# A change to a kernel

A Trainium2 kernel in raw Bass. Each change is traced through the code before it is run; then its result is given, and at the end why.

## The inputs

From the reference program:

~~~python
kernel_name = 'mk_hybrid_d2_jaxref_r8_3f3c28'
~~~

The reference program's inputs, by name, type and shape:

~~~text
L0_attn_a_x: float32 [4, 1024, 128]
L0_attn_a_W_in: float32 [128, 128]
L0_attn_a_b_in: float32 [128]
L0_attn_a_log_A: float32 [16, 8]
L0_attn_a_B_p: float32 [16, 8]
L0_attn_a_C_p: float32 [16, 8]
L0_attn_a_W_out: float32 [128, 128]
L0_attn_a_b_out: float32 [128]
L0_attn_a_gamma: float32 [128]
L0_attn_a_beta: float32 [128]
L0_attn_b_Wq: float32 [128, 128]
L0_attn_b_bq: float32 [128]
L0_attn_b_Wk: float32 [128, 128]
L0_attn_b_bk: float32 [128]
L0_attn_b_Wv: float32 [128, 128]
L0_attn_b_bv: float32 [128]
L0_ffn_gate: float32 [128, 8]
L0_ffn_experts_w1: float32 [8, 128, 512]
L0_ffn_experts_w2: float32 [8, 512, 128]
L0_ffn_experts_w3: float32 [8, 128, 512]
L1_attn_a_Wq: float32 [128, 128]
L1_attn_a_bq: float32 [128]
L1_attn_a_Wk: float32 [128, 128]
L1_attn_a_bk: float32 [128]
L1_attn_a_Wv: float32 [128, 128]
L1_attn_a_bv: float32 [128]
L1_attn_a_Wp: float32 [128, 128]
L1_attn_a_bp: float32 [128]
L1_attn_a_rel_bias_table: float32 [32, 16]
L1_attn_b_w_qkv: float32 [128, 3072]
L1_attn_b_w_out: float32 [1024, 128]
L1_attn_b_ln_g: float32 [128]
L1_attn_b_ln_b: float32 [128]
L1_attn_b_mem_beta: float32 [1, 16, 1, 1]
L1_ffn_w_router: float32 [128, 4]
L1_ffn_w_v: float32 [4, 128, 1024]
L1_ffn_w_proj: float32 [4, 512, 128]
~~~

## The kernel

This version passes the check below. Parts that the changes do not touch are left out, as marked.

~~~python
from contextlib import ExitStack
import concourse.bass as bass
from concourse import mybir
F32 = mybir.dt.float32
U32 = mybir.dt.uint32
I32 = mybir.dt.int32
ALU = mybir.AluOpType
ACT = mybir.ActivationFunctionType
AX_X = mybir.AxisListType.X
P = 128
BATCH, SEQ = 4, 1024
NT = BATCH * SEQ // P
CT = 4
# ... lines 14 to 16 left out
class Scope:
    def __init__(self, nc, ctx, prefix):
        self.nc, self.ctx, self.prefix, self.sems = nc, ctx, prefix, []
    def sb(self, name, shape, dt=F32):
        return self.ctx.enter_context(self.nc.sbuf_tensor(f"{self.prefix}_{name}", shape, dt))
    def ps(self, name, shape, dt=F32):
        return self.ctx.enter_context(self.nc.psum_tensor(f"{self.prefix}_{name}", shape, dt))
    def sem(self, name):
        self.sems.append(self.nc.alloc_semaphore(f"{self.prefix}_{name}"))
# ... lines 26 to 43 left out
def bc(ap, k):
    return ap.unsqueeze(1).to_broadcast([ap.shape[0], k, ap.shape[1]])
def bl(ap, n):
    return ap.unsqueeze(2).to_broadcast([ap.shape[0], ap.shape[1], n])
# ... lines 48 to 88 left out
        self.RS = s.sb("rstd", [P, NT])
        self.xn = s.sb("xn", [P, CT, P])
# ... lines 91 to 97 left out
    def dve_rows(self, c):
        for k in range(CT):
            n = c * CT + k
            last = self.nc.vector.tensor_scalar(self.xn[:, k, :], tile_of(self.g.X, n),
                                                tile_of(self.g.MV, n)[:, 0:1], self.RS[:, bass.ds(n, 1)],
                                                ALU.subtract, ALU.mult)
        return last
def dve_new_stats(nc, dve, g, raw, c, ch):
    for k in range(CT):
        last = nc.vector.bn_stats(raw[:, k, :], tile_of(g.X, c * CT + k))
    ch.link(last)
    for k in range(CT):
        last = nc.vector.bn_aggr(g.mv4[:, k, :], raw[:, k, :])
# ... lines 111 to 115 left out
        norm = Norm(nc, g, s)
# ... lines 117 to 119 left out
        rows = s.sb("rows", [P, 2, P])
# ... lines 121 to 128 left out
        loaded = s.sem("loaded")
        setup, chain, e_ready = s.sem("setup"), s.sem("chain"), s.sem("e_ready")
        consts_ready = s.sem("consts_ready")
        xn_ready, xn_turned, xt_ready = s.sem("xn_ready"), s.sem("xn_turned"), s.sem("xt_ready")
        h_ready, bh_ready, y_ready, o_ready = s.sem("h_ready"), s.sem("bh_ready"), s.sem("y_ready"), s.sem("o_ready")
# ... lines 134 to 238 left out
def expert_layer(nc, g, name, experts, top, weights, gate_w, up_of, down, result=None):
    BF, HF = mybir.dt.bfloat16, mybir.dt.float16
    IB = 4
    E = experts
    K = top * NT
    SLOTS = K + E
# ... lines 245 to 249 left out
    with ExitStack() as ctx:
        s = Scope(nc, ctx, name)
        std, rstd = s.sb("std", [P, NT]), s.sb("rstd", [P, NT])
        xn = s.sb("xn", [P, NT, P])
# ... lines 254 to 256 left out
        first = s.sb("first", [P, NT])
# ... lines 258 to 264 left out
        tiles, done, start = s.sb("tiles", [P, E]), s.sb("done", [P, E]), s.sb("start", [P, E])
# ... lines 266 to 273 left out
        sums, codes = s.sb("sums", [P, top, SLOTS]), s.sb("codes", [P, top, SLOTS])
        held, past_mid, tok, second, spare = (s.sb(n, [P, SLOTS]) for n in ("held", "past_mid", "tok", "second", "spare"))
# ... lines 276 to 284 left out
        xn_rows = nc.dram_tensor(f"{name}_x", (NT * P, P), F32).ap()
        y_rows = nc.dram_tensor(f"{name}_y", (K * P + SLOTS * P, P), F32).ap()
        ps = s.ps("ps", [P, 8, 512])
# ... lines 288 to 294 left out
        S = {n: s.sem(n) for n in names}
# ... lines 296 to 347 left out
                pool.sem_inc(S["made"], 1)
# ... lines 349 to 374 left out
                        nc.gpsimd.tensor_tensor(xc, xc, got[:, top - 1, c * CT:c * CT + CT, :], ALU.add).then_inc(S["x_ready"], 1)
# ... lines 376 to 424 left out
                def turn(c):
                    pe.wait_ge(S["xn_ready"], c + 1)
                    if c >= 4:
                        pe.wait_ge(S["xt_ready"], c - 3)
                    for k in range(CT):
                        last = nc.tensor.transpose(ps[:, c % 4, k * P:k * P + P], xn[:, c * CT + k, :], g.ident[:])
                    last.then_inc(S["xn_turned"], 1)
# ... lines 432 to 610 left out
def landmark_layer(nc, g, wq, bq, wk, bk, wv, bv):
    TB = SEQ // P
# ... lines 613 to 618 left out
        norm = Norm(nc, g, s)
# ... lines 620 to 623 left out
        nmx, sums, rs = s.sb("nmx", [P, TB, 2]), s.sb("sums", [P, TB, 2]), s.sb("rs", [P, TB, 2])
# ... lines 625 to 632 left out
        loaded, made, chain, spread = (s.sem(n) for n in ("loaded", "made", "chain", "spread"))
        xn_ready, turned, copied = s.sem("xn_ready"), s.sem("turned"), s.sem("copied")
# ... lines 635 to 637 left out
        o_ready, x_added = s.sem("o_ready"), s.sem("x_added")
# ... lines 639 to 689 left out
                def turn(b, h):
                    pe.wait_ge(xn_ready, b * 2 + h + 1)
                    pe.wait_ge(copied, b * 4 + h + 1)
                    for k in range(CT):
                        t = nc.tensor.transpose(ps_t[:, k, :], norm.xn[:, k, :], g.ident[:])
                    t.then_inc(turned, 1)
# ... lines 696 to 794 left out
def causal_layer(nc, g, wq, bq, wk, bk, wv, bv, wp, bp, table, wq_sw, bq_sw, wk_sw, bk_sw, rope, onehot):
    H, D = 16, 8
    TB = SEQ // P
    NP = 3
# ... lines 799 to 810 left out
    ROWS = G4 * TB
# ... lines 812 to 820 left out
    def walk(turn_x=idle, project=idle, split=idle, values=idle, stack=idle, top=idle, join=idle, lower=idle,
             scores=idle, products=idle, copy_y=idle, gather_y=idle, turn_y=idle, out=idle):
# ... lines 823 to 898 left out
    with ExitStack() as ctx:
# ... lines 900 to 904 left out
        cs = s.sb("cs", [P, 2, SEQ])
# ... lines 906 to 908 left out
        xn = s.sb("xn", [P, TB, P])
# ... lines 910 to 918 left out
        pt = s.sb("pt", [P, 8, CHUNK])
        ysb, yrs = s.sb("ysb", [P, 2, CHUNK]), s.sb("yrs", [P, TB, G4])
        yy = s.sb("yy", [P, TB, P])
        oT = xn[:].rearrange("p a b -> p (a b)")
# ... lines 923 to 928 left out
        ps = s.ps("ps", [P, 8, 512])
# ... lines 930 to 932 left out
        table_loaded, loaded, bias_made, bias_stored, bias_loaded = (s.sem(n) for n in ("table_loaded", "loaded", "bias_made", "bias_stored", "bias_loaded"))
# ... lines 934 to 937 left out
        xn_ready, xt_ready = s.sem("xn_ready"), s.sem("xt_ready")
# ... lines 939 to 945 left out
        st_ready, p_ready, pv_done = (s.sem(n) for n in ("st_ready", "p_ready", "pv_done"))
# ... lines 947 to 953 left out
        with nc.Block() as block:
            @block.sync
            def _(sp):
# ... lines 957 to 965 left out
                def split(b, side, part):
                    made = {0: (0, piece1), 2: (1, piece2), 3: (2, piece3)}
                    if part in made:
                        k, ready = made[part]
                        sp.wait_ge(ready, b * 2 + side + 1)
                        sp.dma_start(dram_piece[b % 2, side, k].rearrange("d h t -> h d t"), piece[:, k, :]).then_inc(pieces_stored[side], 16)
                def stack(u):
# ... lines 973 to 977 left out
                    for side in range(2):
                        for a in range(NP):
                            rows = stacks[a * NP * D:(a + 1) * NP * D, u % 3, side]
# ... lines 981 to 1002 left out
            def _(pool):
# ... lines 1004 to 1014 left out
            def _(act):
# ... lines 1016 to 1026 left out
                def split(b, side, part):
                    k = b * 2 + side
                    if part == 0:
                        act.wait_ge(full_ready, k * 2 + 2)
                        if k:
                            act.wait_ge(pieces_stored[1 - side], (k + 1) // 2 * NP * 16)
                        nc.scalar.activation(piece[:, 0, :], full[:], ACT.Copy).then_inc(piece1, 1)
                    if part == 2:
                        act.wait_ge(rest1, k + 1)
                        nc.scalar.activation(piece[:, 1, :], full[:], ACT.Copy).then_inc(piece2, 1)
# ... lines 1037 to 1068 left out
            def _(pe):
# ... lines 1070 to 1085 left out
                def project(b, side, h, n):
                    pe.wait_ge(xt_ready, b + 1)
                    claim(n)
                    for i in range(2):
                        last = nc.tensor.matmul(slot(n)[:, i, :], w[:, 2 * side + i, :], xt[:, h * CHUNK:h * CHUNK + CHUNK], start=True, stop=True)
                    last.then_inc(slot_filled, 1)
# ... lines 1092 to 1132 left out
                def products(u, bi):
                    u, bi = (u, bi - 1) if bi else (u - 1, NB - 1)
                    q4, kt = blocks[bi]
                    lo, _, hi = span(q4, kt)
# ... lines 1137 to 1171 left out
            def _(dve):
# ... lines 1173 to 1189 left out
                def project(b, side, h, n):
                    k = b * 4 + side * 2 + h
                    tt = slice(h * CHUNK, h * CHUNK + CHUNK)
                    dve.wait_ge(slot_filled, n + 1)
                    for i in range(2):
                        last = nc.vector.scalar_tensor_tensor(rot[:, i], slot(n)[:, i, :], bcol[:, 2 * side + i:2 * side + i + 1], cs[:, i, tt], ALU.add, ALU.mult)
                    last.then_inc(slot_free[n % 2], 1)
                    dve.wait_ge(slot_free[n % 2], n // 2 + 1)
                    if h == 0 and k:
                        dve.wait_ge(piece3, k // 2)
                    nc.vector.tensor_tensor(full[:, tt], rot[:, 0], rot[:, 1], ALU.add).then_inc(full_ready, 1)
                    dve.wait_ge(full_ready, k + 1)
                def split(b, side, part):
                    k = b * 2 + side
                    if part == 1:
                        dve.wait_ge(piece1, k + 1)
                        nc.vector.tensor_tensor(full[:], full[:], piece[:, 0, :], ALU.subtract).then_inc(rest1, 1)
                    if part == 3:
                        dve.wait_ge(piece2, k + 1)
                        dve.wait_ge(rest1, k + 1)
                        nc.vector.tensor_tensor(piece[:, 2, :], full[:], piece[:, 1, :], ALU.subtract).then_inc(piece3, 1)
# ... lines 1211 to 1238 left out
                def lower(u, n):
# ... lines 1240 to 1242 left out
                    turned = slot_row(n)[0:ROWS, 0:P]
# ... lines 1244 to 1249 left out
                def gather_y(u, n):
# ... lines 1251 to 1254 left out
                    turned = slot_row(n).rearrange("p (t j d) -> p t j d", t=TB, j=G4)
# ... lines 1256 to 1260 left out
                def out(b, n):
                    dve.wait_ge(slot_filled, n + 1)
                    xb = g.X[:, b * TB:b * TB + TB, :]
# ... lines 1264 to 1266 left out
                    for k in range(TB):
                        last = nc.vector.bn_stats(raw[:, k, :], g.X[:, b * TB + k, :])
# ... lines 1269 to 1271 left out
                    ch.link(last)
                    ch.link(nc.vector.tensor_copy(g.MV[:, b * TB:b * TB + TB, :], mv8[:]))
                walk(turn_x=turn_x, project=project, split=split, top=top, values=values, join=join, lower=lower, gather_y=gather_y, out=out)
        s.clear()
def memory_layer(nc, g, wq, wk, wv, w_out, ln_g, ln_b, mem_beta, rope):
    H, D, SEG = 16, 64, 32
    W = SEQ // SEG
    QH = 4
    NQ = H // QH
    PB = QH // 2
# ... lines 1282 to 1288 stand in the diff
        w2 = s.sb("w2", [P, 2, H // 2, P])
        wv_s = s.sb("wv", [P, H * D])
        wo = s.sb("wo", [P, H // 2, P])
        lncol = s.sb("lncol", [P, 2])
# ... lines 1293 to 1328 stand in the diff
            return ap.rearrange("p (e k) d -> p e k d", e=2)
        def over(ap, n):
            return ap.rearrange("p (e k) -> p e k", e=2).unsqueeze(3).to_broadcast([P, 2, PB, n])
        def sorted_heads(ap):
# ... lines 1333 to 1372 stand in the diff
                for b in range(BATCH):
                    pool.wait_ge(S["made"], b + 1)
                    nc.gpsimd.affine_select(out=mask[32 * b:32 * b + 32], in_=mask[32 * b:32 * b + 32], compare_op=ALU.is_ge, fill=-1.0e30,
                                            base=0, pattern=[[0, PB], [-1, SEG]], channel_multiplier=1).then_inc(S["made"], 1)
                pool.wait_ge(S["made"], 5)
                nc.gpsimd.memset(mem[:], 0.0).then_inc(S["made"], 1)
                pool.wait_ge(S["made"], 6)
                nc.gpsimd.memset(mem[:, :, :, :, D:E1], 1.0e-6).then_inc(S["made"], 1)
                pool.wait_ge(S["made"], 7)
                nc.gpsimd.memset(uu[:, :, :, D:E1], 1.0).then_inc(S["made"], 1)
                pool.wait_ge(S["made"], 8)
                nc.gpsimd.memset(own[:], 0.0).then_inc(S["made"], 1)
                for b in range(BATCH):
# ... lines 1386 to 1495 stand in the diff
                            for b in range(BATCH):
                                tok = slice(SEG * b, SEG * b + SEG)
# ... lines 1498 to 1546 stand in the diff
                dve.wait_ge(S["g_ready"], 1)
                dve.wait_ge(S["made"], 13)
# ... lines 1549 to 1576 stand in the diff
                    nc.vector.scalar_tensor_tensor(s1[:].rearrange("p (e k) t -> p e (k t)", e=2), score_view, SCALE, bc(mask[:].rearrange("p k t -> p (k t)"), 2),
                                                   ALU.mult, ALU.add).then_inc(S["s1_ready"], 1)
                    nc.vector.reciprocal(rd[:].rearrange("p (e k) -> p e k", e=2), prev_view[:, :, :, D]).then_inc(S["rd_ready"], 1)
                    dve.wait_ge(S["s1_ready"], j + 1)
                    nc.vector.tensor_reduce(nm[:], s1[:], AX_X, ALU.max, negate=True).then_inc(S["nm_ready"], 1)
                    dve.wait_ge(S["rd_ready"], j + 1)
                    nc.vector.tensor_tensor(pairs(u1[:]), prev_view[:, :, :, 0:D], over(rd[:], D), ALU.mult).then_inc(S["u1_ready"], 1)
                    nc.vector.scalar_tensor_tensor(dn[:].rearrange("p (e k) -> p e k", e=2), num_view[:, :, :, D], 1.0e-6,
# ... lines 1585 to 1621 stand in the diff
                        for b in range(BATCH):
                            last = nc.vector.bn_aggr(mvb[:, b, :], raw[:, b, :])
                        x_chain.link(last)
# ... lines 1625 to 1631 stand in the diff
def build(nc, a, out):
    with ExitStack() as ctx:
        s = Scope(nc, ctx, "g")
        g = Globals()
        g.X = s.sb("x", [P, NT, P])
        g.MV, g.mv4 = s.sb("mv", [P, NT, 2]), s.sb("mv4", [P, CT, 2])
        g.ident, g.ones = s.sb("ident", [P, P]), s.sb("ones", [P, P])
        g.eps, g.iota8 = s.sb("eps", [P, 1]), s.sb("iota8", [P, 8])
        g.stored = s.sem("stored")
        E0, E1 = a["L0_ffn_gate"].shape[1], a["L1_ffn_w_router"].shape[1]
        first_weights, later_weights = ctx.enter_context(ExitStack()), ctx.enter_context(ExitStack())
        s0 = Scope(nc, first_weights, "w0")
        w13, w2 = s0.sb("w13", [P, E0, 1024]), s0.sb("w2", [P, E0, 4, P])
        gate = s0.sb("gate", [P, E0])
        g.weights_loaded = s.sem("weights_loaded")
        def load_weights(sp):
            for dst, src in ((gate[:], a["L0_ffn_gate"]), (w13[:, :, 0:512], a["L0_ffn_experts_w1"].rearrange("e h i -> h e i")),
                             (w13[:, :, 512:1024], a["L0_ffn_experts_w3"].rearrange("e h i -> h e i")),
                             (w2[:], a["L0_ffn_experts_w2"].rearrange("e (b i) h -> i e b h", i=P))):
# ... lines 1651 to 1653 left out
        def load_later_weights():
# ... lines 1655 to 1657 left out
            with nc.Block() as block:
                @block.sync
                def _(sp):
# ... lines 1661 to 1685 left out
def shape_constants():
    import math
    import numpy as np
    T, D = 1024, 8
# ... lines 1690 to 1692 left out
    rope = np.stack([np.tile(np.concatenate([cos, cos]), (16, 1)), np.tile(np.concatenate([-sin, sin]), (16, 1))], 1)
# ... lines 1694 to 1738 left out
~~~

## The check

Each version is built for the chip and then run in the instruction-level simulator with its race detector on. The run must end, and the outputs must be finite and agree with the reference within bounds. A version can fail by a data race, a semaphore race, a deadlock, NaN or inf, wrong values, a read of memory that it has not written, or a refusal by the build. The simulator fills memory that was never written with NaN and refuses most reads of bytes that still belong to an earlier tile. The race detector takes semaphore waits and drains, with what follows from them, as order. Queue order serves between TensorE's matmuls and transposes, except in the row-tile case below; on another engine it does not order a compute instruction's write after an earlier compute instruction's read, whatever the distance. It also counts as data races, when nothing orders them, two engines on one PSUM bank and 32-partition quadrant, reads included; two matmuls from different row tiles of one tiling mode into one bank and quadrant; and two Pool instructions in which different Q7 cores both read or both write the same 16 partitions, the cores being counted from each operand's start partition. A wait on an engine's compute instruction covers its earlier compute instructions. Most reads of SBUF or PSUM bytes last written under another tensor's name are refused, padding included.

## Change 1, to the kernel above

~~~diff
--- before.py
+++ after.py
@@ -1282,7 +1282,10 @@
     SCALE = D ** -0.5
     E1 = D + 1
     PR, NU, SC = 0, PB * E1, 2 * PB * E1
+    UP, OT, OUT = 4, 192, 384
     N = W * NQ
+    LEARNED = N - NQ
+    GROUP = 4 * NQ
     with ExitStack() as ctx:
         s = Scope(nc, ctx, "im")
         norm = Norm(nc, g, s)
@@ -1293,36 +1296,35 @@
         cs = s.sb("cs", [P, 2, SEG])
         mask = s.sb("mask", [P, PB, SEG])
         gate = s.sb("gate", [P, 3, H])
+        xn = s.sb("xn2", [P, 2, CT, P])
         XT = s.sb("xt_all", [P, W, BATCH * SEG])
         ee, rr = s.sb("ee", [P, 4 * P]), s.sb("rr", [P, 4 * P])
-        mates = s.sb("mates", [P, 4 * P])
-        t1, t2 = s.sb("t1", [P, 4 * P]), s.sb("t2", [P, 4 * P])
+        t1, t2, mates = s.sb("t1", [P, 4 * P]), s.sb("t2", [P, 2, 4 * P]), s.sb("mates", [P, 2, 4 * P])
         rope_qk = s.sb("rope_qk", [P, 2, 2 * PB, P])
-        el = s.sb("el", [P, 2, 2 * PB, P])
+        el = s.sb("el", [P, 3, 2 * PB, P])
         mem = s.sb("mem", [P, NQ, BATCH, PB, E1])
         lift = s.sb("lift", [P, NQ, 2, QH * D])
         u1, uu = s.sb("u1", [P, QH, D]), s.sb("uu", [P, 2, QH, E1])
         rd, dn = s.sb("rd", [P, QH]), s.sb("dn", [P, QH])
         s1 = s.sb("s1", [P, QH, SEG])
-        pe_, pt = s.sb("pe_", [P, QH, SEG]), s.sb("pt", [P, 2, QH, SEG])
+        pe_, pn, pt = s.sb("pe_", [P, QH, SEG]), s.sb("pn", [P, QH, SEG]), s.sb("pt", [P, QH, SEG])
         pt_e = s.sb("pt_e", [P, 2, QH, BATCH, SEG])
         own = s.sb("own", [P, BATCH, SEG])
-        nm, sm, rs = s.sb("nm", [P, QH]), s.sb("sm", [P, 2, QH]), s.sb("rs", [P, 2, QH])
-        m1, m2 = s.sb("m1", [P, 2, QH, D]), s.sb("m2", [P, 2, QH, D])
-        oo = s.sb("oo", [P, H * D])
-        ot = s.sb("ot", [P, H // 2, P])
+        nm, sm, rs = s.sb("nm", [P, QH]), s.sb("sm", [P, 2, QH]), s.sb("rs", [P, QH])
+        m1 = s.sb("m1", [P, 2, QH, D])
+        oT = s.sb("ot", [P, 2, H // 2, BATCH, 4, SEG])
         raw, mvb = s.sb("raw", [P, BATCH, 6]), s.sb("mvb", [P, BATCH, 2])
         ps = s.ps("ps", [P, 8, 512])
-        UP = 4
-        b_first = ps[:, 2, :]
-        b_lift, b_out, b_pv = ps[:, UP, :], ps[:, UP + 1, 0:P], ps[:, UP + 3, 0:QH * D]
+        b_qk, b_lift = ps[:, 2, :], ps[:, 3, :]
         b_up = ps[:, UP:UP + BATCH, 0:PB * E1]
-        b_turn = ps[:, UP + 1:UP + 3, :].rearrange("p a b -> p (a b)")
-        names = ("loaded", "made", "g_ready", "setup", "xn_ready", "turned", "xt_ready", "proj_ready", "lift_ready", "lifted",
-                 "er_ready", "mates_ready", "t2_ready", "ab_used", "el_ready", "rope_ready", "recalled", "rd_ready", "u1_ready", "u_ready", "s1_ready", "nm_ready",
-                 "den_ready", "dn_ready", "p_ready", "pt_ready", "m1_ready", "sums_gated", "rsum_ready", "pv_ready", "upd_ready", "m2_ready",
-                 "mem_ready", "pte_ready", "o_ready", "ot_ready", "ot_copied", "out_ready", "x_ready", "stats")
+        b_ot = ps[:, UP:UP + PB, OT:OT + P]
+        b_out = ps[:, UP:UP + BATCH, OUT:OUT + P]
+        names = ("rows_loaded", "gate_loaded", "loaded", "made", "g_ready", "setup", "xn_ready", "turned", "xt_ready", "proj_ready", "t2_ready", "mates_even", "mates_odd",
+                 "ab_used", "er_ready", "el_ready", "rope_ready", "lift_ready", "lifted", "scored", "recalled", "s1_ready", "rd_ready", "nm_ready",
+                 "u1_ready", "u_ready", "den_ready", "dn_ready", "m1_ready", "p_ready", "sums_gated", "rsum_ready", "pn_ready", "pt_ready", "pte_ready",
+                 "upd_ready", "mem_ready", "weighed", "ot_copied", "out_ready", "x_ready", "stats")
         S = {n: s.sem(n) for n in names}
+        mates_ready = (S["mates_even"], S["mates_odd"])
         def both_banks(first, width):
             return ps[:, 0:2, first:first + width]
         def pairs(ap):
@@ -1333,40 +1335,40 @@
             return ap.rearrange("p (k e) d -> p e k d", e=2)
         prev_view, num_view = (both_banks(c, PB * E1).rearrange("p e (k d) -> p e k d", k=PB) for c in (PR, NU))
         score_view = both_banks(SC, PB * SEG)
-        def b_qk(k):
-            return ps[:, 2 + k % 2, :]
+        def values_of(j):
+            return lift[:, j % NQ, 0].rearrange("p (h d) -> p h d", h=QH)
+        products = {}
+        for i in range(W // 4):
+            for n in range(8):
+                slot = GROUP * i + GROUP + 4 + 2 * n
+                if i == W // 4 - 1:
+                    slot = N + 3 if n < 4 else N + 4
+                products.setdefault(slot, []).append((i, n))
+        products_by, sums_by, added, summed = {}, {}, 0, 0
+        for k in range(-1, N + 5):
+            products_by[k] = added
+            sums_by[k] = summed
+            added += len(products.get(k, ()))
+            summed += sum(n % 4 == 3 for _, n in products.get(k, ()))
         def idle(*_):
             pass
-        def values_of(k):
-            return lift[:, k % NQ, 0].rearrange("p (h d) -> p h d", h=QH)
-        def walk(lift=idle, project=idle, learn=idle, recall=idle, weigh=idle, turn=idle, add=idle):
-            for k in range(N + 4):
-                w, slot = k // NQ, k % NQ
-                if k <= N:
-                    lift(k)
-                if k < N:
-                    project(k)
-                if 0 <= k - 2 < N:
-                    learn(k - 2)
-                if 0 <= k - 1 < N:
-                    recall(k - 1)
-                if 0 <= k - 2 < N:
-                    weigh(k - 2)
-                if slot == 2 and w:
-                    turn(w, k)
-                if slot == 3 and w:
-                    add(w, k)
         with nc.Block() as block:
             @block.sync
             def _(sp):
+                sp.dma_start(lncol[:, 0:1], ln_g.rearrange("(p a) -> p a", a=1)).then_inc(S["rows_loaded"], 16)
+                sp.dma_start(lncol[:, 1:2], ln_b.rearrange("(p a) -> p a", a=1)).then_inc(S["rows_loaded"], 16)
+                sp.dma_start(gate[:, 0, :], mem_beta.rearrange("a h b c -> (a h b c)").partition_broadcast(P)).then_inc(S["gate_loaded"], 16)
                 for i, m in enumerate((wq, wk)):
                     sp.dma_start(w2[:, i], m.rearrange("d (n f) -> d n f", f=P)).then_inc(S["loaded"], 16)
+                sp.dma_start(cs[:], rope).then_inc(S["loaded"], 16)
                 sp.dma_start(wv_s[:], wv).then_inc(S["loaded"], 16)
                 sp.dma_start(wo[:], w_out.rearrange("(n f) d -> f n d", f=P)).then_inc(S["loaded"], 16)
-                sp.dma_start(lncol[:, 0:1], ln_g.rearrange("(p a) -> p a", a=1)).then_inc(S["loaded"], 16)
-                sp.dma_start(lncol[:, 1:2], ln_b.rearrange("(p a) -> p a", a=1)).then_inc(S["loaded"], 16)
-                sp.dma_start(cs[:], rope).then_inc(S["loaded"], 16)
-                sp.dma_start(gate[:, 0, :], mem_beta.rearrange("a h b c -> (a h b c)").partition_broadcast(P)).then_inc(S["loaded"], 16)
+                for k in range(N):
+                    sp.wait_ge(S["t2_ready"], k + 1)
+                    if k >= 2:
+                        sp.wait_ge(S["rope_ready"], k - 1)
+                    for odd in range(2):
+                        sp.dma_start(mates[1 - odd:P:2, k % 2, :], t2[odd:P:2, k % 2, :]).then_inc(mates_ready[k % 2], 16)
             @block.gpsimd
             def _(pool):
                 nc.gpsimd.memset(mask[:], 0.0).then_inc(S["made"], 1)
@@ -1386,110 +1388,146 @@
                     pool.wait_ge(S["made"], 9 + b)
                     nc.gpsimd.memset(own[SEG * b:SEG * b + SEG, b, :], 1.0).then_inc(S["made"], 1)
                 pool.wait_ge(S["made"], 13)
-                def lift(k):
-                    j = k - 3
-                    if 0 <= j < N:
-                        mix(j)
-                def mix(j):
-                    q = j % NQ
-                    if q == 0 and j:
-                        pool.wait_ge(S["ot_ready"], j // NQ)
-                    pool.wait_ge(S["m1_ready"], j + 1)
-                    pool.wait_ge(S["m2_ready"], j + 1)
-                    nc.gpsimd.tensor_tensor(sorted_heads(oo[:, q * QH * D:(q + 1) * QH * D].rearrange("p (h d) -> p h d", h=QH)), pairs(m1[:, q % 2]), pairs(m2[:, q % 2]), ALU.add).then_inc(S["o_ready"], 1)
-                def project(k):
-                    if k >= 2:
-                        pool.wait_ge(S["recalled"], k - 1)
-                    pool.wait_ge(S["mates_ready"], k + 1)
-                    seg = lambda ap: ap.rearrange("p (n t) -> p n t", t=SEG)
-                    nc.gpsimd.tensor_tensor(seg(t2[:]), seg(mates[:]), bc(cs[:, 1, :], 4 * P // SEG), ALU.mult).then_inc(S["t2_ready"], 1)
-                    pool.wait_ge(S["ab_used"], k + 1)
-                    pool.wait_ge(S["t2_ready"], k + 1)
-                    nc.gpsimd.tensor_tensor(rope_qk[:, k % 2].rearrange("p a b -> p (a b)"), t1[:], t2[:], ALU.add).then_inc(S["rope_ready"], 1)
-                def recall(j):
+                def spread(j):
                     pool.wait_ge(S["pt_ready"], j + 1)
                     if j >= 2:
-                        pool.wait_ge(S["pv_ready"], j - 1)
+                        pool.wait_ge(S["weighed"], j - 1)
                     shape = [P, QH, BATCH, SEG]
-                    nc.gpsimd.tensor_tensor(pt_e[:, j % 2], pt[:, j % 2].unsqueeze(2).to_broadcast(shape), own[:].unsqueeze(1).to_broadcast(shape), ALU.mult).then_inc(S["pte_ready"], 1)
-                walk(lift=lift, project=project, recall=recall)
-                mix(N - 2)
-                mix(N - 1)
+                    nc.gpsimd.tensor_tensor(pt_e[:, j % 2], pt[:].unsqueeze(2).to_broadcast(shape), own[:].unsqueeze(1).to_broadcast(shape), ALU.mult).then_inc(S["pte_ready"], 1)
+                def rotate(k):
+                    if k >= 2:
+                        pool.wait_ge(S["scored"], k - 1)
+                    pool.wait_ge(S["ab_used"], k + 1)
+                    pool.wait_ge(mates_ready[k % 2], 32 * (k // 2 + 1))
+                    nc.gpsimd.tensor_tensor(rope_qk[:, k % 2].rearrange("p a b -> p (a b)"), t1[:], mates[:, k % 2, :], ALU.subtract).then_inc(S["rope_ready"], 1)
+                for k in range(N + 3):
+                    if 0 <= k - 3 < N:
+                        spread(k - 3)
+                    if k < N:
+                        rotate(k)
             @block.scalar
             def _(act):
                 norm.act_std(act)
-                act.wait_ge(S["loaded"], 128)
+                act.wait_ge(S["rows_loaded"], 32)
+                act.wait_ge(S["gate_loaded"], 16)
                 nc.scalar.activation(gate[:, 1, :], gate[:, 0, :], ACT.Exp, scale=-1.0)
                 nc.scalar.activation(gate[:, 2, :], gate[:, 0, :], ACT.Exp).then_inc(S["g_ready"], 1)
                 for c in range(2 * BATCH):
                     b, h = c // 2, c % 2
                     act.wait_ge(S["turned"], c + 1)
-                    nc.scalar.activation(XT[:, h * 16:h * 16 + 16, b * SEG:b * SEG + SEG], b_first.rearrange("p (w t) -> p w t", t=SEG), ACT.Identity,
+                    nc.scalar.activation(XT[:, h * 16:h * 16 + 16, b * SEG:b * SEG + SEG], ps[:, 2 + c % 2, :].rearrange("p (w t) -> p w t", t=SEG), ACT.Identity,
                                          scale=lncol[:, 0:1], bias=lncol[:, 1:2]).then_inc(S["xt_ready"], 1)
-                def lift_out(k):
-                    act.wait_ge(S["lift_ready"], k + 1)
-                    first, last = (0 if k < N else 1), (2 if k else 1)
-                    nc.scalar.activation(lift[:, k % NQ, first:last], b_lift.rearrange("p (a b) -> p a b", a=2)[:, first:last], ACT.Copy).then_inc(S["lifted"], 1)
-                def project(k):
+                def copy_out(j):
+                    act.wait_ge(S["weighed"], j + 1)
+                    w, q = j // NQ, j % NQ
+                    if j >= 2 * GROUP and j % GROUP == 0:
+                        act.wait_ge(S["out_ready"], 8 * (j // GROUP - 1))
+                    nc.scalar.activation(oT[:, w // 4 % 2, q * PB:q * PB + PB, :, w % 4, :], b_ot.rearrange("p n (b t) -> p n b t", t=SEG), ACT.Copy).then_inc(S["ot_copied"], 1)
+                def features(k):
                     act.wait_ge(S["proj_ready"], k + 1)
                     if k:
                         act.wait_ge(S["el_ready"], k)
-                    nc.scalar.activation(ee[:], b_qk(k), ACT.Exp)
-                    nc.scalar.activation(rr[:], b_qk(k), ACT.Relu).then_inc(S["er_ready"], 1)
+                    nc.scalar.activation(ee[:], b_qk, ACT.Exp)
+                    nc.scalar.activation(rr[:], b_qk, ACT.Relu).then_inc(S["er_ready"], 1)
                 def recall(j):
                     act.wait_ge(S["nm_ready"], j + 1)
                     if j:
-                        act.wait_ge(S["pt_ready"], j)
+                        act.wait_ge(S["pn_ready"], j)
                     for h in range(QH):
                         last = nc.scalar.activation(pe_[:, h, :], s1[:, h, :], ACT.Exp, bias=nm[:, h:h + 1], accum_out=sm[:, j % 2, h:h + 1])
                     last.then_inc(S["p_ready"], 1)
-                def turn(w, k):
-                    act.wait_ge(S["ot_ready"], w)
-                    nc.scalar.activation(ot[:].rearrange("p a b -> p (a b)"), b_turn, ACT.Copy).then_inc(S["ot_copied"], 1)
-                walk(lift=lift_out, project=project, recall=recall, turn=turn)
+                def lift_out(k):
+                    act.wait_ge(S["lift_ready"], k + 1)
+                    if k >= NQ:
+                        act.wait_ge(S["weighed"], k - NQ + 1)
+                    nc.scalar.activation(lift[:, k % NQ].rearrange("p a b -> p (a b)"), b_lift, ACT.Copy).then_inc(S["lifted"], 1)
+                for k in range(-1, N + 5):
+                    if 0 <= k - 4 < N:
+                        copy_out(k - 4)
+                    if k + 1 < N:
+                        features(k + 1)
+                    if 0 <= k - 2 < N:
+                        recall(k - 2)
+                    if 0 <= k < N:
+                        lift_out(k)
             @block.tensor
             def _(pe):
-                def lift_in(k):
-                    if k >= 3:
-                        pe.wait_ge(S["mem_ready"], k - 2)
-                    if k:
-                        pe.wait_ge(S["lifted"], k)
-                    if k < N:
-                        q = k % NQ
-                        last = nc.tensor.matmul(b_lift[:, 0:QH * D], XT[:, k // NQ, :], wv_s[:, q * QH * D:(q + 1) * QH * D], start=True, stop=True)
-                    if k:
-                        pe.wait_ge(S["el_ready"], k)
-                        for n in range(PB):
-                            last = nc.tensor.transpose(b_lift[:, QH * D + n * P:QH * D + n * P + P], el[:, (k - 1) % 2, PB + n, :], g.ident[:])
-                    last.then_inc(S["lift_ready"], 1)
-                def project(k):
-                    q = k % NQ
-                    if k >= 2:
-                        pe.wait_ge(S["ab_used"], k - 1)
-                    x = XT[:, k // NQ, :]
-                    for i in range(2):
-                        for n in range(PB):
-                            c = (i * PB + n) * P
-                            last = nc.tensor.matmul(b_qk(k)[:, c:c + P], w2[:, i, q * PB + n, :], x, start=True, stop=True)
-                    last.then_inc(S["proj_ready"], 1)
                 def for_heads(fn):
                     for blk in range(PB):
                         for b in range(BATCH):
                             for parity in range(2):
                                 last = fn(slice(D * parity, D * parity + D), parity, blk, b, slice(SEG * b, SEG * b + SEG))
                     return last
+                def score(j):
+                    r = j % 2
+                    pe.wait_ge(S["rope_ready"], j + 1)
+                    if j:
+                        pe.wait_ge(S["m1_ready"], j)
+                    for_heads(lambda half, bank, blk, b, tok: nc.tensor.matmul(ps[tok, bank, SC + blk * SEG:SC + blk * SEG + SEG], rope_qk[half, r, blk, tok], rope_qk[half, r, PB + blk, tok],
+                                                                               start=True, stop=True, skip_group_check=True)).then_inc(S["scored"], 1)
+                def weigh(j):
+                    pe.wait_ge(S["m1_ready"], j + 1)
+                    if LEARNED:
+                        pe.wait_ge(S["mem_ready"], min(j + 1, LEARNED))
+                    if j:
+                        pe.wait_ge(S["ot_copied"], j)
+                    if j >= LEARNED:
+                        pe.wait_ge(S["x_ready"], sums_by[j + 4])
+                    pe.wait_ge(S["pte_ready"], j + 1)
+                    for n in range(PB):
+                        nc.tensor.matmul(ps[:, UP + n, OT:OT + P], m1[:, j % 2, 2 * n:2 * n + 2, :].rearrange("p h d -> p (h d)"), g.ident[:], start=True, stop=False, skip_group_check=True)
+                    for n in range(PB):
+                        for e in range(2):
+                            last = nc.tensor.matmul(ps[D * e:D * e + D, UP + n, OT:OT + P], values_of(j)[:, 2 * n + e, :], pt_e[:, j % 2, PB * e + n].rearrange("p b t -> p (b t)"),
+                                                    start=False, stop=True, skip_group_check=True)
+                    last.then_inc(S["weighed"], 1)
+                def prev(j):
+                    q, r = j % NQ, j % 3
+                    if j >= NQ:
+                        pe.wait_ge(S["mem_ready"], j - NQ + 1)
+                    for_heads(lambda half, bank, blk, b, tok: nc.tensor.matmul(ps[tok, bank, PR + blk * E1:PR + blk * E1 + E1], el[half, r, PB + blk, tok], mem[half, q, b, blk, :],
+                                                                               start=True, stop=True, skip_group_check=True))
+                def num(j):
+                    q, r = j % NQ, j % 3
+                    for_heads(lambda half, bank, blk, b, tok: nc.tensor.matmul(ps[tok, bank, NU + blk * E1:NU + blk * E1 + E1], el[half, r, blk, tok], mem[half, q, b, blk, :],
+                                                                               start=True, stop=True, skip_group_check=True)).then_inc(S["recalled"], 1)
+                def lift_values(k):
+                    q = k % NQ
+                    if k:
+                        pe.wait_ge(S["lifted"], k)
+                    nc.tensor.matmul(b_lift[:, 0:QH * D], XT[:, k // NQ, :], wv_s[:, q * QH * D:(q + 1) * QH * D], start=True, stop=True)
+                def project(k):
+                    q = k % NQ
+                    if k:
+                        pe.wait_ge(S["ab_used"], k)
+                        pe.wait_ge(S["er_ready"], k)
+                    x = XT[:, k // NQ, :]
+                    for i in range(2):
+                        for n in range(PB):
+                            c = (i * PB + n) * P
+                            last = nc.tensor.matmul(b_qk[:, c:c + P], w2[:, i, q * PB + n, :], x, start=True, stop=True)
+                    last.then_inc(S["proj_ready"], 1)
+                def product(k, i, n):
+                    half, b = n // 4, n % 4
+                    pe.wait_ge(S["ot_copied"], min(k - 3, N))
+                    if LEARNED and k - 4 < LEARNED:
+                        pe.wait_ge(S["mem_ready"], k - 3)
+                    if sums_by[k] or n >= 4:
+                        pe.wait_ge(S["x_ready"], 2 * i + half)
+                    first = 4 * half
+                    for f in range(first, first + 4):
+                        last = nc.tensor.matmul(b_out[:, b, :], oT[:, i % 2, f, b].rearrange("p s t -> p (s t)"), wo[:, f, :], start=(f == first), stop=(f == first + 3))
+                    last.then_inc(S["out_ready"], 1)
                 def learn(j):
-                    k, r = j + 2, j % 2
+                    r = j % 2
                     pe.wait_ge(S["u_ready"], j + 1)
-                    pe.wait_ge(S["lifted"], min(k + 1, N + 1))
+                    pe.wait_ge(S["lifted"], j + 1)
                     if j:
                         pe.wait_ge(S["mem_ready"], j)
-                        pe.wait_ge(S["m2_ready"], j)
-                    if k - 3 >= NQ:
-                        pe.wait_ge(S["ot_copied"], (k - 3) // NQ)
-                    if k - 4 >= NQ:
-                        pe.wait_ge(S["x_ready"], (k - 4) // NQ)
-                    keys = lift[:, (j + 1) % NQ, 1].rearrange("p (n f) -> p n f", f=P)
+                        pe.wait_ge(S["ot_copied"], j)
+                    if sums_by[j + 3]:
+                        pe.wait_ge(S["x_ready"], sums_by[j + 3])
+                    keys = lift[:, j % NQ, 1].rearrange("p (n f) -> p n f", f=P)
                     for blk in range(PB):
                         for parity in range(2):
                             half = slice(D * parity, D * parity + D)
@@ -1498,49 +1536,40 @@
                                 last = nc.tensor.matmul(b_up[half, b, blk * E1:blk * E1 + E1], keys[tok, blk, half], uu[tok, r, PB * parity + blk, :],
                                                         start=True, stop=True, skip_group_check=True)
                     last.then_inc(S["upd_ready"], 1)
-                def recall(j):
-                    q, r = j % NQ, j % 2
-                    pe.wait_ge(S["el_ready"], j + 1)
-                    pe.wait_ge(S["rope_ready"], j + 1)
-                    if j:
-                        pe.wait_ge(S["m1_ready"], j)
-                    if j >= NQ:
-                        pe.wait_ge(S["mem_ready"], j - NQ + 1)
-                    score = lambda half, bank, blk, b, tok: nc.tensor.matmul(ps[tok, bank, SC + blk * SEG:SC + blk * SEG + SEG], rope_qk[half, r, blk, tok], rope_qk[half, r, PB + blk, tok], start=True, stop=True, skip_group_check=True)
-                    prev = lambda half, bank, blk, b, tok: nc.tensor.matmul(ps[tok, bank, PR + blk * E1:PR + blk * E1 + E1], el[half, r, PB + blk, tok], mem[half, q, b, blk, :], start=True, stop=True, skip_group_check=True)
-                    num = lambda half, bank, blk, b, tok: nc.tensor.matmul(ps[tok, bank, NU + blk * E1:NU + blk * E1 + E1], el[half, r, blk, tok], mem[half, q, b, blk, :], start=True, stop=True, skip_group_check=True)
-                    for_heads(score)
-                    for_heads(prev)
-                    for_heads(num).then_inc(S["recalled"], 1)
-                def weigh(j):
-                    pe.wait_ge(S["pte_ready"], j + 1)
-                    pe.wait_ge(S["mem_ready"], j + 1)
-                    for h in range(QH):
-                        last = nc.tensor.matmul(b_pv[:, h * D:h * D + D], pt_e[:, j % 2, h].rearrange("p b t -> p (b t)"), values_of(j)[:, h % PB * 2 + h // PB, :], start=True, stop=True)
-                    last.then_inc(S["pv_ready"], 1)
-                def turn(w, k):
-                    pe.wait_ge(S["o_ready"], w * NQ)
-                    pe.wait_ge(S["mem_ready"], min(k - 1, N))
-                    for n in range(H // 2):
-                        last = nc.tensor.transpose(b_turn[:, n * P:n * P + P], oo[:, n * P:n * P + P], g.ident[:])
-                    last.then_inc(S["ot_ready"], 1)
-                def add(w, k):
-                    pe.wait_ge(S["ot_copied"], w)
-                    pe.wait_ge(S["mem_ready"], min(k - 1, N))
-                    for n in range(H // 2):
-                        last = nc.tensor.matmul(b_out, ot[:, n, :], wo[:, n, :], start=(n == 0), stop=(n == H // 2 - 1))
-                    last.then_inc(S["out_ready"], 1)
-                pe.wait_ge(S["loaded"], 128)
+                def lift_keys(k):
+                    pe.wait_ge(S["el_ready"], k + 1)
+                    for n in range(PB):
+                        last = nc.tensor.transpose(b_lift[:, QH * D + n * P:QH * D + n * P + P], el[:, k % 3, PB + n, :], g.ident[:])
+                    last.then_inc(S["lift_ready"], 1)
                 pe.wait_ge(S["made"], 13)
                 for c in range(2 * BATCH):
                     pe.wait_ge(S["xn_ready"], c + 1)
-                    if c:
-                        pe.wait_ge(S["xt_ready"], c)
+                    if c >= 2:
+                        pe.wait_ge(S["xt_ready"], c - 1)
                     for n in range(CT):
-                        last = nc.tensor.transpose(b_first[:, n * P:n * P + P], norm.xn[:, n, :], g.ident[:])
+                        last = nc.tensor.transpose(ps[:, 2 + c % 2, n * P:n * P + P], xn[:, c % 2, n, :], g.ident[:])
                     last.then_inc(S["turned"], 1)
                 pe.wait_ge(S["xt_ready"], 2 * BATCH)
-                walk(lift=lift_in, project=project, learn=learn, recall=recall, weigh=weigh, turn=turn, add=add)
+                pe.wait_ge(S["loaded"], 80)
+                for k in range(-1, N + 5):
+                    if 0 <= k - 2 < N:
+                        score(k - 2)
+                    if 0 <= k - 4 < N:
+                        weigh(k - 4)
+                    if 0 <= k - 2 < N:
+                        prev(k - 2)
+                    if 0 <= k < N:
+                        lift_values(k)
+                    if 0 <= k - 2 < N:
+                        num(k - 2)
+                    if k + 1 < N:
+                        project(k + 1)
+                    for i, n in products.get(k, ()):
+                        product(k, i, n)
+                    if 0 <= k - 3 < LEARNED:
+                        learn(k - 3)
+                    if 0 <= k < N:
+                        lift_keys(k)
             @block.vector
             def _(dve):
                 norm.dve_rstd(dve)
@@ -1549,28 +1578,49 @@
                 nc.vector.tensor_scalar_add(gate[:, 1:3, :], gate[:, 1:3, :], 1.0).then_inc(S["setup"], 1)
                 dve.wait_ge(S["setup"], 1)
                 for c in range(2 * BATCH):
-                    if c:
-                        dve.wait_ge(S["turned"], c)
-                    norm.dve_rows(c).then_inc(S["xn_ready"], 1)
+                    if c >= 2:
+                        dve.wait_ge(S["turned"], c - 1)
+                    for n in range(CT):
+                        t = c * CT + n
+                        last = nc.vector.tensor_scalar(xn[:, c % 2, n, :], g.X[:, t, :], g.MV[:, t, 0:1], norm.RS[:, t:t + 1], ALU.subtract, ALU.mult)
+                    last.then_inc(S["xn_ready"], 1)
+                dve.wait_ge(S["loaded"], 80)
                 x_chain = Chain(dve, S["stats"])
-                def project(k):
-                    seg = lambda ap: ap.rearrange("p (n t) -> p n t", t=SEG)
-                    tab = lambda i: bc(cs[:, i, :], 4 * P // SEG)
-                    if k >= 2:
-                        remember(k - 2)
-                    dve.wait_ge(S["er_ready"], k + 1)
-                    if k:
-                        dve.wait_ge(S["rope_ready"], k)
-                    nc.vector.stream_shuffle(mates[:], b_qk(k), [i ^ 1 for i in range(32)]).then_inc(S["mates_ready"], 1)
-                    nc.vector.tensor_tensor(seg(t1[:]), seg(b_qk(k)), tab(0), ALU.mult).then_inc(S["ab_used"], 1)
-                    nc.vector.scalar_tensor_tensor(el[:, k % 2].rearrange("p a b -> p (a b)"), ee[:], 1.0, rr[:], ALU.min, ALU.add).then_inc(S["el_ready"], 1)
+                seg = lambda ap: ap.rearrange("p (n t) -> p n t", t=SEG)
+                tab = lambda i: bc(cs[:, i, :], 4 * P // SEG)
+                split = lambda ap: ap.rearrange("p (e k) -> p e k", e=2)
                 def remember(j):
                     dve.wait_ge(S["upd_ready"], j + 1)
                     m = mem[:, j % NQ].rearrange("p b k e -> p b (k e)")
                     nc.vector.tensor_tensor(m, m, b_up, ALU.add).then_inc(S["mem_ready"], 1)
-                def learn(j):
-                    if j >= N - 2:
-                        remember(j)
+                def sines(k):
+                    dve.wait_ge(S["er_ready"], k + 1)
+                    if k >= 2:
+                        dve.wait_ge(mates_ready[k % 2], 32 * (k // 2))
+                    nc.vector.tensor_tensor(seg(t2[:, k % 2, :]), seg(b_qk), tab(1), ALU.mult).then_inc(S["t2_ready"], 1)
+                def cosines(k):
+                    if k:
+                        dve.wait_ge(S["rope_ready"], k)
+                    nc.vector.tensor_tensor(seg(t1[:]), seg(b_qk), tab(0), ALU.mult).then_inc(S["ab_used"], 1)
+                def features(k):
+                    if k >= 3:
+                        dve.wait_ge(S["recalled"], k - 2)
+                    nc.vector.scalar_tensor_tensor(el[:, k % 3].rearrange("p a b -> p (a b)"), ee[:], 1.0, rr[:], ALU.min, ALU.add).then_inc(S["el_ready"], 1)
+                def sums(j):
+                    q = j % NQ
+                    dve.wait_ge(S["p_ready"], j + 1)
+                    nc.vector.tensor_tensor(split(rs[:]), split(sm[:, j % 2]), gate[:, 2, q * QH:q * QH + QH].rearrange("p (k e) -> p e k", e=2), ALU.mult).then_inc(S["sums_gated"], 1)
+                def shares(j):
+                    dve.wait_ge(S["sums_gated"], j + 1)
+                    nc.vector.reciprocal(rs[:], rs[:]).then_inc(S["rsum_ready"], 1)
+                def scale_p(j):
+                    dve.wait_ge(S["rsum_ready"], j + 1)
+                    nc.vector.tensor_tensor(pn[:], pe_[:], bl(rs[:], SEG), ALU.mult).then_inc(S["pn_ready"], 1)
+                def turn_p(j):
+                    dve.wait_ge(S["pn_ready"], j + 1)
+                    if j:
+                        dve.wait_ge(S["pte_ready"], j)
+                    nc.vector.transpose(pt[:].rearrange("p a b -> p (a b)"), pn[:].rearrange("p a b -> p (a b)")).then_inc(S["pt_ready"], 1)
                 def recall(j):
                     q, r = j % NQ, j % 2
                     dve.wait_ge(S["recalled"], j + 1)
@@ -1585,37 +1635,26 @@
                                                    gate[:, 1, q * QH:q * QH + QH].rearrange("p (k e) -> p e k", e=2), ALU.add, ALU.mult).then_inc(S["den_ready"], 1)
                     dve.wait_ge(S["lifted"], j + 1)
                     dve.wait_ge(S["u1_ready"], j + 1)
+                    if 2 <= j < LEARNED:
+                        dve.wait_ge(S["upd_ready"], j - 1)
                     nc.vector.tensor_tensor(pairs(uu[:, r, :, 0:D]), sorted_heads(values_of(j)), pairs(u1[:]), ALU.subtract).then_inc(S["u_ready"], 1)
                     dve.wait_ge(S["den_ready"], j + 1)
                     nc.vector.reciprocal(dn[:], dn[:]).then_inc(S["dn_ready"], 1)
                     dve.wait_ge(S["dn_ready"], j + 1)
                     if j >= 2:
-                        dve.wait_ge(S["o_ready"], j - 1)
-                    nc.vector.tensor_tensor(pairs(m1[:, r]), num_view[:, :, :, 0:D], over(dn[:], D), ALU.mult).then_inc(S["m1_ready"], 1)
-                    dve.wait_ge(S["p_ready"], j + 1)
-                    if j >= 2:
-                        dve.wait_ge(S["pte_ready"], j - 1)
-                        dve.wait_ge(S["m2_ready"], j - 1)
-                    split = lambda ap: ap.rearrange("p (e k) -> p e k", e=2)
-                    nc.vector.tensor_tensor(split(rs[:, r]), split(sm[:, r]), gate[:, 2, q * QH:q * QH + QH].rearrange("p (k e) -> p e k", e=2), ALU.mult).then_inc(S["sums_gated"], 1)
-                    nc.vector.transpose(pt[:, r].rearrange("p a b -> p (a b)"), pe_[:].rearrange("p a b -> p (a b)")).then_inc(S["pt_ready"], 1)
-                    dve.wait_ge(S["sums_gated"], j + 1)
-                    nc.vector.reciprocal(rs[:, r], rs[:, r]).then_inc(S["rsum_ready"], 1)
-                def weigh(j):
-                    dve.wait_ge(S["pv_ready"], j + 1)
-                    dve.wait_ge(S["rsum_ready"], j + 1)
-                    if j >= 2:
-                        dve.wait_ge(S["o_ready"], j - 1)
-                    nc.vector.tensor_tensor(m2[:, j % 2], b_pv.rearrange("p (h d) -> p h d", h=QH), bl(rs[:, j % 2], D), ALU.mult).then_inc(S["m2_ready"], 1)
-                def add(w, k):
-                    dve.wait_ge(S["out_ready"], w)
-                    j, tile = (w - 1) % 4, (w - 1) // 4
-                    for b in range(BATCH):
-                        rows = g.X[SEG * j:SEG * j + SEG, tile + b * (SEQ // P), :]
-                        last = nc.vector.tensor_tensor(rows, b_out[SEG * b:SEG * b + SEG], rows, ALU.add)
-                    last.then_inc(S["x_ready"], 1)
-                    if j == 3:
-                        dve.wait_ge(S["x_ready"], w)
+                        dve.wait_ge(S["weighed"], j - 1)
+                    nc.vector.tensor_tensor(sorted_heads(m1[:, r]), num_view[:, :, :, 0:D], over(dn[:], D), ALU.mult).then_inc(S["m1_ready"], 1)
+                def add(k):
+                    done = products_by[k] + len(products[k])
+                    dve.wait_ge(S["out_ready"], done)
+                    dve.wait_ge(S["upd_ready"], min(k - 2, LEARNED))
+                    tile, half = (done // 4 - 1) // 2, (done // 4 - 1) % 2
+                    rows = g.X[:, tile:NT:SEQ // P, :]
+                    if half:
+                        dve.wait_ge(S["x_ready"], 2 * tile + 1)
+                    nc.vector.tensor_tensor(rows, rows, b_out, ALU.add).then_inc(S["x_ready"], 1)
+                    if half:
+                        dve.wait_ge(S["x_ready"], 2 * tile + 2)
                         for b in range(BATCH):
                             last = nc.vector.bn_stats(raw[:, b, :], g.X[:, tile + b * (SEQ // P), :])
                         x_chain.link(last)
@@ -1625,7 +1664,26 @@
                         for b in range(BATCH):
                             last = nc.vector.tensor_copy(g.MV[:, tile + b * (SEQ // P), :], mvb[:, b, :])
                         x_chain.link(last)
-                walk(project=project, learn=learn, recall=recall, weigh=weigh, add=add)
+                for k in range(N + 5):
+                    if 0 <= k - 4 < LEARNED:
+                        remember(k - 4)
+                    if k < N:
+                        sines(k)
+                    if 0 <= k - 3 < N:
+                        sums(k - 3)
+                    if k < N:
+                        cosines(k)
+                    if 0 <= k - 3 < N:
+                        shares(k - 3)
+                    if k < N:
+                        features(k)
+                    if 0 <= k - 3 < N:
+                        scale_p(k - 3)
+                        turn_p(k - 3)
+                    if 0 <= k - 2 < N:
+                        recall(k - 2)
+                    if any(n % 4 == 3 for _, n in products.get(k, ())):
+                        add(k)
         s.clear()
 class Globals:
     pass
~~~

### Trace

**1. The diff, hunk by hunk.**
- Constants: UP, OT, OUT = 4, 192, 384; N = 128; LEARNED = 124; GROUP = 16.
- Buffers: new `xn2`, `pn`, `oT` of [P,2,8,4,4,32]; `t2` and `mates` get two slots, `el` three; `pt`, `rs` drop to one; `oo`, `m2` go.
- PSUM: bank 2 `b_qk`, bank 3 `b_lift`, banks 4–7 shared by `b_up` (0:130), `b_ot` (banks 4–5, 192:320) and `b_out` (384:512).
- Semaphores: split load counts, `mates_even`/`mates_odd`, `scored`, `weighed`, `pn_ready`.
- Host tables: `products`, `products_by`, `sums_by`.
- SP: loads reordered, plus two pair-swap DMAs per k. Pool: `spread`, `rotate`. ACT, PE and DVE: new skewed loops.

**2. Loads and the first phase.** `loaded` counts wq, wk, cs, wv, wo: 5 × 16 = 80, the value PE and DVE wait for. `rows_loaded` is 32, `gate_loaded` 16; ACT waits for both. For c ≥ 2, DVE rewrites `xn[:, c % 2]` after `turned` c−1, and PE rewrites bank 2 + c%2 after `xt_ready` c−1, so slot c−2 is released. `xt_ready` 8 precedes bank 2 and 3 reuse.

**3. The pair swap.** Is the rope still the same sum? Before: t1 + q[i^1]·cs1[i]. Now `t2` = q·cs1 at its own row, `mates[i]` = t2[i^1], and rope = t1 − mates. These agree if cs1 has opposite signs within a pair; the rope table for this layer is not printed, so this rests on ordinary rotation. The two DMAs fill even and odd partitions, so all 128 rows are written. The partition step of 2 sits in dim 0 of a DMA; the Trainium skill's DMA page takes the partition from dim 0, and the one-row rule is for compute engines.

**4. Swap semaphores.** k = 0: 32 on even; k = 1: 32 on odd; k = 2: even reaches 64, and `rotate(2)` waits 32·2. Could DMA k and k+2 mix on one semaphore? SP waits `rope_ready` k+1 before issuing k+2, and `rotate(k)` had waited for the full 32. `sines(k)` waits 32·(k//2) before rewriting its t2 slot. `t1` is rewritten after `rope_ready` k.

**5. Banks 2 and 3.** `project(k)` waits `ab_used` k and `er_ready` k, so DVE and ACT have both left bank 2. Do ACT and DVE read it together? `sines(k)` waits `er_ready` k+1, after Relu and Exp. Bank 3: `lift_values(k)` waits `lifted` k; `lift_out(k)` waits `lift_ready` k+1.

**6. Banks 0 and 1.** `score(j)` waits `m1_ready` j, and m1 is the last DVE read of recall(j−1). DVE enters recall(j) on `recalled` j+1, set by the last num matmul. Parity picks both row half and bank, so row tiles do not meet in a bank.

**7. Banks 4–7, the riskiest part.** At iteration k PE runs weigh(k−4), product(k), learn(k−3).
- k = 26: weigh(22) waits `mem_ready` 23 (remember(22) done) and `ot_copied` 22. product n = 3 waits `ot_copied` 23, so copy_out(22) is done. learn(23) also waits `ot_copied` 23 and `mem_ready` 23.
- add(26) waits `out_ready` 4 and `upd_ready` 24, so learn(23) and copy_out(22) precede its read.
- Does weigh(23) at k = 27 write banks 4–5 under add(26)? It waits `mem_ready` 24, from remember(23), which DVE issues after add(26); a wait covers earlier ones.
- Tail: weigh(127) at k = 131 waits `x_ready` sums_by[131] = 14, covering add(130). The four products at 131 wait `ot_copied` 128 and `x_ready` 14; those at 132 wait 15. add(131): done = 60, tile 7 half 0; add(132): 64, half 1.

learn's row tiles b go to banks UP+b, one each.

**8. Written bits.** weigh starts each bank over 128 partitions, then adds two 64-partition halves with start=False; no other start falls between. Later starts clear bits, not data, as the Trainium skill's PSUM page states, so `b_out` parts from k = 20, 22, 24 survive until add(26).

**9. Values.** m1 is stored in natural order by `sorted_heads`, so 2n:2n+2 is a feature block. `pt_e` index PB·e+n is head 2n+e, matching `values_of(j)[:, 2n+e]`. `rs` and `pn` share the (e k) order. Product rows are 32·(w%4)+t, matching `g.X[:, tile:NT:8]`; halves sum f 0–3 and 4–7.

**10. SBUF reuse.**
- `el[k%3]`: `recalled` k−2 covers num(k−3) and the earlier lift_keys(k−3).
- `lift` slot: `weighed` k−3 covers weigh(k−4), with learn(k−4) earlier on PE, itself after `u_ready`.
- `uu`: `upd_ready` j−1; for j ≥ 124, is it open? remember(122) and remember(123) at k = 126, 127 wait 123 and 124 first.
- `s1`, `nm`: sums(k−3) waits `p_ready` k−2 before recall(k−2).
- `rs`: `p_ready` j+1 implies `pn_ready` j.
- `pn`: turn_p(j−1) is covered by the `s1_ready` wait in recall(j), a later DVE instruction.
- `pt`: `pte_ready` j. `pt_e` and `m1`: `weighed` j−1.
- `oT`: for i < 7 product i starts at 16i+20 with `ot_copied` 16i+17, past the needed 16i+16, and the last tile's products wait `ot_copied` 128, just the needed count; copy_out(16(i+2)) waits `out_ready` 8(i+1).

u1 and dn rewrites in recall(j+1) follow `recalled`, hence `m1_ready` of j.

**11. Deadlock.** In iteration k, PE's project(k+1) needs cosines(k), which needs rotate(k−1), which needs score(k−3): all earlier. DVE recall(k−2) needs num(k−2) and weigh(k−4), both ahead of project. lift_keys(k) needs DVE features(k), which needs num(k−3) and, through sums, ACT recall(k−3) from iteration k−1. add(k) needs learn(k−3), which needs `u_ready` k−2 from the prior DVE iteration. No cycle shows.

**12. Legality and space.** DVE reads take one PSUM input each; Pool touches only SBUF. Growth is about 32 KiB, mostly `oT`, and this scope comes to roughly 125 KiB; which weights stay resident is left out, so the total cannot be formed.

**13. Weighing.** Every traced reuse has a closing wait. The riskiest new access is add's four-bank read beside weigh, closed by `mem_ready` through remember issued after add, and by `x_ready` in the tail. The remaining doubts are space and the unseen rope table. The forecast is a pass.

Verdict before the run: it passes the check (chance of passing: 80 in 100).

### Result

The version passed the check. It also gave the right result on a Trainium2 chip.

## Why change 1 passed

A near version failed with a data race:

~~~text
PsumBankConflict: PSUM bank conflict (core 0): DVE READ(im_ps) and the earlier PE WRITE(im_ps) both use PSUM bank 4, partitions 0-31, and nothing orders them: the earlier instruction is PE instruction #9291 and engine DVE is only synchronized with PE instructions through #9282.
Prior Instruction I-35702 :  PE Matmult out=[dt.float32@im_ps_set+2113:[[4096, 64], [1, 65]]] in=[dt.float32@im_uu_set+325:[[520, 32], [1, 65]], dt.float32@im_lift_set+1920:[[2048, 32], [1, 64]]] start_tensor_calc=True stop_tensor_calc=True tile_size=(32, 64) tile_position=(0, 0) 
[cut]
~~~

From that version to this one:

~~~diff
--- before.py
+++ after.py
@@ -1343,5 +1343,5 @@
                 slot = GROUP * i + GROUP + 4 + 2 * n
                 if i == W // 4 - 1:
-                    slot = N + 2 + n // 2 if n < 4 else N + 4
+                    slot = N + 3 if n < 4 else N + 4
                 products.setdefault(slot, []).append((i, n))
         products_by, sums_by, added, summed = {}, {}, 0, 0
@@ -1472,4 +1472,6 @@
                     if j:
                         pe.wait_ge(S["ot_copied"], j)
+                    if j >= LEARNED:
+                        pe.wait_ge(S["x_ready"], sums_by[j + 4])
                     pe.wait_ge(S["pte_ready"], j + 1)
                     for n in range(PB):
@@ -1646,4 +1648,5 @@
                     done = products_by[k] + len(products[k])
                     dve.wait_ge(S["out_ready"], done)
+                    dve.wait_ge(S["upd_ready"], min(k - 2, LEARNED))
                     tile, half = (done // 4 - 1) // 2, (done // 4 - 1) % 2
                     rows = g.X[:, tile:NT:SEQ // P, :]
~~~

The place most likely to break is `add(k)`, where DVE reads `b_out` across banks 4–7. PE issues `learn(k - 3)` after the products of the same iteration, and it writes `b_up` in those banks. `out_ready` covers PE only up to the last product. The line that keeps it right is `dve.wait_ge(S["upd_ready"], min(k - 2, LEARNED))`. At k = 26 it waits for 24, which is `learn(23)`.

The near version lacked that line. Its message pairs a DVE read of bank 4 with a PE matmul whose output starts at 2113 = 4·512 + 65. That is `b_up`, b = 0, blk = 1. The operand offsets agree: 325 = 260 + 65 gives uu slot 1, and 1920 = 3·512 + 384 gives lift slot 3, so j % 4 = 3, as 23 is.

PE #9291 is nine after #9282. If #9282 is the last product matmul, the ninth in `learn` is exactly blk 1, parity 0, b 0. The message does not name the DVE instruction; it is likely `add`.

The rule, two engines on one bank and quadrant with nothing ordering them, comes from the message, and the PSUM skill page states it too. The slot move and the `x_ready` wait in `weigh` concern the tail; no run shown isolates them.

The trace in hindsight. The forecast was right. Step 7 decided it: "add(26) waits `out_ready` 4 and `upd_ready` 24, so learn(23) and copy_out(22) precede its read" is the order whose absence the near version's message reports. Step 13 ranked the neighbouring pair, `add` beside `weigh`, as riskiest; the recorded conflict was with `learn`.

Recounted and holding: `x_ready` 14 at k = 131, done = 60 and 64, the `oT` release counts, and growth near 32 KiB. 

Step 3 rested on the unprinted rope table, and step 12 left the space total open. The pass settles both for the simulator, and the chip run also gave the right result.

To carry over. When a PSUM bank is shared by column ranges between a DVE reader and several PE writers, check that a wait, in one direction or the other, orders the reader with every write PE issues into that bank around it, including those issued after the matmul whose result it reads. A wait on the producer leaves the later writes unordered.
